# A change to a kernel

A Trainium2 kernel in raw Bass. Each change is traced through the code before it is run; then its result is given, and at the end why.

## The inputs

The reference program's inputs, by name, type and shape:

~~~text
L0_attn_hidden_states: float32 [1, 1024, 512]
L0_attn_qkv_w: float32 [12288, 512]
L0_attn_out_w: float32 [512, 4096]
L0_attn_gate_w: float32 [4096, 512]
L0_attn_norm_w: float32 [4096]
L0_ffn_w1: float32 [1376, 512]
L0_ffn_w3: float32 [1376, 512]
L0_ffn_w2: float32 [512, 1376]
L0_ffn_lora_A1: float32 [16, 512]
L0_ffn_lora_B1: float32 [1376, 16]
L0_ffn_lora_A3: float32 [16, 512]
L0_ffn_lora_B3: float32 [1376, 16]
L0_ffn_lora_A2: float32 [16, 1376]
L0_ffn_lora_B2: float32 [512, 16]
L1_attn_w_qkv: float32 [1536, 512]
L1_attn_q_ln_w: float32 [512]
L1_attn_q_ln_b: float32 [512]
L1_attn_k_ln_w: float32 [512]
L1_attn_k_ln_b: float32 [512]
L1_attn_w_out: float32 [512, 512]
L1_ffn_inter_w: float32 [512, 2048]
L1_ffn_inter_b: float32 [2048]
L1_ffn_output_w: float32 [2048, 512]
L1_ffn_output_b: float32 [512]
~~~

## The kernel

This version passes the check below. Parts that the changes do not touch are left out, as marked.

~~~python
import concourse.bass as bass
from concourse import mybir
from contextlib import ExitStack
F32 = mybir.dt.float32
F32R = mybir.dt.float32r
BF16 = mybir.dt.bfloat16
ALU = mybir.AluOpType
ACT = mybir.ActivationFunctionType
AX = mybir.AxisListType
P = 128
T = 1024
NT = T // P
D = 512
KT = D // P
BANK = 512
# ... lines 16 to 24 left out
LR = 96
LORA_SCALE = 2.0
H1, DH1 = 32, 16
CLIP = 8.0
F1 = 2048
NF1 = F1 // P
def split_hi(engine, hi, src):
    return engine.tensor_scalar(hi, src, 1.0, 0.0, ALU.mult, ALU.add)
# ... lines 33 to 60 left out
        nc.vector.tensor_tensor(b["xh_l"][:, :, t * P:(t + 1) * P],
                                b["ps"][:, t, :].rearrange("p (k q) -> p k q", k=KT),
                                b["xh_h"][:, :, t * P:(t + 1) * P], ALU.subtract).then_inc(s("ln_lo"), 1)
# ... lines 64 to 72 left out
    nc.gpsimd.tensor_scalar(b["shift"][:, one], b["meanvar"][:, t, 0:1], b["rstd"][:, one], -1.0, ALU.mult, ALU.mult
                            ).then_inc(s("ln_shift"), 1)
# ... lines 75 to 91 left out
            last = nc.tensor.transpose(b["ps"][:, t, k * P:(k + 1) * P], b["xn"][:, t % 2, k * P:(k + 1) * P],
                                       b["ident"][:, :])
        last.then_inc(s("ln_transposed"), 1)
def mm3(nc, out, w_hi, w_lo, x_hi, x_lo, start, stop):
    nc.tensor.matmul(out, w_hi, x_hi, start=start, stop=False)
    nc.tensor.matmul(out, w_hi, x_lo, start=False, stop=False)
    return nc.tensor.matmul(out, w_lo, x_hi, start=False, stop=stop)
def stage_attention0(nc, top, x_dram, wqkgv, wout, cst_dram, normw_dram):
    ctx = ExitStack()
    with ctx:
        def sb(name, shape, dt=F32):
            return ctx.enter_context(nc.sbuf_tensor(f"a0_{name}", shape, dt))
        s = Sems(nc, ctx, "a0")
        ps = ctx.enter_context(nc.psum_tensor("a0_ps", [P, 8, BANK], F32))
# ... lines 106 to 109 left out
        xh_h, xh_l = sb("xh_h", [P, KT, T], F32R), sb("xh_l", [P, KT, T], F32R)
        raw = sb("raw", [P, W4 + 512])
        w_h, w_l = sb("w_h", [P, G4, W4], F32R), sb("w_l", [P, G4, W4], F32R)
# ... lines 113 to 117 left out
        qT, kT, qdT = sb("qT", [P, T]), sb("kT", [P, T]), sb("qdT", [P, T])
# ... lines 119 to 132 left out
        ident = top["ident"]
        heads_of = lambda ap: ap.rearrange("p (c q) -> p c q", c=NC)
        block = ctx.enter_context(nc.Block())
        PROJ = [0, 7, 10, 13]
        Q_UNIT, K_UNIT, G_UNIT = [0, 1, 0, 1], [1, 0, 1, 0], [0, 1, 0, 1]
        @block.sync
        def _(sp):
# ... lines 140 to 174 left out
        def _(pool):
# ... lines 176 to 225 left out
        def _(act):
# ... lines 227 to 259 left out
        def _(dve):
# ... lines 261 to 346 left out
        def _(pe):
# ... lines 348 to 407 left out
            def score(n, first):
                pe.wait_ge(s("k_ready"), n + 1)
                if not first:
                    pe.wait_ge(s("state_done"), n)
                for c in range(NC):
                    q = slice(c * P, (c + 1) * P)
                    last = nc.tensor.transpose(TU[:, q], kT[:, q], ident[:, :])
                last.then_inc(s("keys_turned"), 1)
                if not first:
                    pe.wait_ge(s("gated"), n)
                for c in range(NC):
                    q = slice(c * P, (c + 1) * P)
                    last = nc.tensor.matmul(SC[:, q], kT[:, q], qT[:, q], start=True, stop=True)
                last.then_inc(s("scores_done"), 1)
# ... lines 422 to 478 left out
def stage_ffn0(nc, top, w1_dram, w3_dram, w2_dram, lora_a_dram, lora_b2_dram):
    ctx = ExitStack()
    with ctx:
        def sb(name, shape, dt=F32):
            return ctx.enter_context(nc.sbuf_tensor(f"f0_{name}", shape, dt))
        s = Sems(nc, ctx, "f0")
        ps = ctx.enter_context(nc.psum_tensor("f0_ps", [P, 8, BANK], F32))
        H1, H3, DELTA, OUT = ps[:, 0, :], ps[:, 1, :], ps[:, 2, :], 4
        xh_h, xh_l = sb("xh_h", [P, KT, T], F32R), sb("xh_l", [P, KT, T], F32R)
        WC = 512 + P
        raw = {w: sb(f"raw{w}", [P, WC]) for w in (1, 3, 2)}
        w_h = {w: sb(f"w{w}_h", [P, WC], F32R) for w in (1, 3, 2)}
        w_l = {w: sb(f"w{w}_l", [P, 512], F32R) for w in (1, 3, 2)}
# ... lines 492 to 496 left out
        low = sb("low", [LR, 2, T])
# ... lines 498 to 503 left out
        block = ctx.enter_context(nc.Block())
# ... lines 505 to 507 left out
        w_dram = {1: w1_dram, 3: w3_dram, 2: w2_dram}
        FREED = {1: "w1_split", 3: "w3_split", 2: "w2_merged"}
        @block.sync
        def _(sp):
# ... lines 512 to 523 left out
        def _(pool):
# ... lines 525 to 571 left out
            def turn(step):
                split_a2(step)
                split(1, step + 1)
                split_w2(step)
                split(3, step + 1)
# ... lines 577 to 582 left out
        def _(act):
# ... lines 584 to 596 left out
        def _(dve):
# ... lines 598 to 632 left out
        def _(pe):
# ... lines 634 to 683 left out
                    step(f + n0, half, False, False)
            out(False, True, 2 * NF0)
def stage_attention1(nc, top, a):
    ctx = ExitStack()
# ... lines 688 to 700 stand in the diff
            return ctx.enter_context(nc.sbuf_tensor(f"a1q_{name}", shape, dt))
        s = Sems(nc, ctx, "a1q")
        ps = ctx.enter_context(nc.psum_tensor("a1q_ps", [P, 8, BANK], F32))
# ... lines 704 to 720 stand in the diff
            for c in range(3):
                if c:
# ... lines 723 to 730 stand in the diff
                pool.wait_ge(s("raw_in"), 16 * c + 16)
                for k in tiles:
                    w = slice(k * D, (k + 1) * D)
                    split_hi(nc.gpsimd, w_h[:, c % 2, w], raw[:, w]).then_inc(s("w_hi"), 1)
# ... lines 735 to 737 left out
            def moments(m):
                r = slice(m % R, m % R + 1)
                pool.wait_ge(s("stats"), m + 1)
                nc.gpsimd.tensor_scalar(ve[:, r], mv[:, m % R, 1:2], 1.0, EPS, ALU.mult, ALU.add).then_inc(s("ve"), 1)
                pool.wait_ge(s("ve"), m + 1)
                nc.gpsimd.tensor_tensor(rs[:, r], ve[:, r], top["neg_half"][:, 0:1], ALU.pow).then_inc(s("rs"), 1)
# ... lines 744 to 812 stand in the diff
                    ln_tensor(nc, pe, s, b, (FIRST,))
                pe.wait_ge(s("w_split"), k + 1)
                for m in range(FIRST):
                    if k == 0:
                        pe.wait_ge(s("ln_lo"), m + 1)
                    part(m, k)
            for m in range(FIRST, 3 * NT):
# ... lines 820 to 832 stand in the diff
PAIRS = H1 // 2
# ... lines 834 to 900 stand in the diff
            return ctx.enter_context(nc.sbuf_tensor(f"a1h_{name}", shape, dt))
        s = Sems(nc, ctx, "a1h")
        ps = ctx.enter_context(nc.psum_tensor("a1h_ps", [P, 8, BANK], F32))
        S = [ps[:, 2 * i:2 * i + 2, :] for i in range(2)]
        M = [ps[:, 4 + i, :] for i in range(3)]
# ... lines 906 to 919 stand in the diff
        osb = [sb(f"osb{i}", [P, BANK]) for i in range(2)]
# ... lines 921 to 1000 stand in the diff
                width = STEPS[n][2]
                skip = max(0, 2 * P - width)
                nc.scalar.activation(pr[n % SLOTS][:, 2 * i:2 * i + 2, 0:width], S[at % 2][:, :, skip:skip + width],
                                     ACT.Exp, scale=0.25).then_inc(s("score_taken"), 1)
            def take_output(g, half):
                act.wait_ge(s("values_done"), NS * g + (4, NS)[half])
                if g:
                    act.wait_ge(s("max_made"), MAX_AT[("out", g - 1, half)] + 1)
                nc.scalar.copy(osb[half][:, :], O).then_inc(s("o_taken"), 1)
# ... lines 1010 to 1029 stand in the diff
            nc.vector.memset(O, 0.0).then_inc(s("o_clear"), 1)
# ... lines 1031 to 1043 stand in the diff
                        out=masked[:, at % 3, 0:width], in0=M[at % 3][:, 0:width], in1=mask[:, BANK - width:],
                        scale=-1.0, scalar=BIG, op0=ALU.add, op1=ALU.min, accum_out=to).then_inc(s("max_taken"), 1)
                else:
                    nc.vector.tensor_reduce(to, M[at % 3][:, 0:width], AX.X, ALU.max, negate=True
                                            ).then_inc(s("max_taken"), 1)
                if k == NP - 1:
                    dve.wait_ge(s("max_taken"), at + 1)
                    nc.vector.tensor_tensor(mx[p % 2][:, :].rearrange("p (h t) -> p h t", h=2), mx2[p % 2][:, :, :, 0],
                                            mx2[p % 2][:, :, :, 1], ALU.min).then_inc(s("combined"), 1)
            def max_row(p):
                at = MAX_AT[("row", p)]
                dve.wait_ge(s("max_made"), at + 1)
                if p >= 2:
                    dve.wait_ge(s(f"max_in{(p - 2) % SETS}"), 32 * ((p - 2) // SETS + 1))
                nc.vector.tensor_copy(crow[p % 2][:, :], M[at % 3][0:2 * NT, 0:P]).then_inc(s("max_taken"), 1)
            def output(g, half):
                at = MAX_AT[("out", g, half)]
                dve.wait_ge(s("max_made"), at + 1)
                rows = M[at % 3].rearrange("p (t h d) -> p t h d", t=4, h=4)
                if g or half:
                    dve.wait_ge(s("max_taken"), MAX_AT[("out", g, 0) if half else ("out", g - 1, 1)] + 1)
                nc.vector.reciprocal(rsum[:, :, :, :], rows[:, :, :, DH1:V1]).then_inc(s("rsum_ready"), 1)
# ... lines 1066 to 1069 left out
                                        ).then_inc(s("max_taken"), 1)
            def pieces(p, k0, k1):
                for k in range(k0, k1 if p < PAIRS else k0):
                    maximum(p, k)
            pieces(0, 0, NP)
# ... lines 1075 to 1122 stand in the diff
                for h in range(2):
                    rows = slice(ROWS * h, ROWS * (h + 1))
                    last = nc.tensor.matmul(out[:, h, 0:w], KTs[p % SETS][rows, kt * P:(kt + 1) * P],
                                            QT[p % SETS][rows, q0 + width - w:q0 + width], start=True,
                                            stop=not (steepest and kt * P == q0))
                if steepest and kt * P == q0:
                    if n == 0:
                        pe.wait_ge(s("later_ready"), 2)
                    for h in range(2):
                        last = nc.tensor.matmul(out[:, h, w - width:w - width + P], identb[:, :], laterb[:, :],
                                                start=False, stop=True)
                last.then_inc(s("score_made"), 1)
# ... lines 1135 to 1141 stand in the diff
                w = max(width, 2 * P)
                nc.tensor.matmul(out[:, 0:w], QT[p % SETS][rows, t * P:(t + 1) * P],
                                 KTs[p % SETS][rows, c * BANK:c * BANK + w], start=True, stop=True
                                 ).then_inc(s("max_made"), 1)
            def max_row(p):
                at = MAX_AT[("row", p)]
                pe.wait_ge(s("combined"), p + 1)
                out = max_bank(at)
# ... lines 1150 to 1169 stand in the diff
                                            stop=n == 3 or n == NS - 1, tile_position=(0, 32 * j))
                last.then_inc(s("values_done"), 1)
            def pieces(p, k0, k1):
                for k in range(k0, k1 if p < PAIRS else k0):
                    piece(p, k)
# ... lines 1175 to 1218 stand in the diff
            output(QUADS - 1, 1)
def attention1_out(nc, top, attn, w_dram):
    ctx = ExitStack()
    with ctx:
        def sb(name, shape, dt=F32):
            return ctx.enter_context(nc.sbuf_tensor(f"a1o_{name}", shape, dt))
        s = Sems(nc, ctx, "a1o")
        ps = ctx.enter_context(nc.psum_tensor("a1o_ps", [P, 8, BANK], F32))
        t_h, t_l = sb("t_h", [P, KT, T], F32R), sb("t_l", [P, KT, T], F32R)
        raw = sb("raw", [P, KT * D])
        w_h, w_l = sb("w_h", [P, KT * D], F32R), sb("w_l", [P, KT * D], F32R)
        x = top["x"]
        block = ctx.enter_context(nc.Block())
        bank = lambda t: ps[:, t, :].rearrange("p (k q) -> p k q", k=KT)
        @block.sync
        def _(sp):
            for k in range(KT):
                w = slice(k * D, (k + 1) * D)
                sp.dma_start(raw[:, w], w_dram[:, w]).then_inc(s(f"raw_in{k}"), 16)
        @block.gpsimd
        def _(pool):
            for k in range(KT):
                w = slice(k * D, (k + 1) * D)
                pool.wait_ge(s(f"raw_in{k}"), 16)
                split_hi(nc.gpsimd, w_h[:, w], raw[:, w]).then_inc(s("w_hi"), 1)
                pool.wait_ge(s("w_hi"), k + 1)
                nc.gpsimd.tensor_tensor(w_l[:, w], raw[:, w], w_h[:, w], ALU.subtract).then_inc(s("w_split"), 1)
        @block.scalar
        def _(act):
            for t in range(NT):
                act.wait_ge(s("turned"), t + 1)
                nc.scalar.copy(t_h[:, :, t * P:(t + 1) * P], bank(t)).then_inc(s("hi"), 1)
        @block.vector
        def _(dve):
            for t in range(NT):
                dve.wait_ge(s("hi"), t + 1)
                nc.vector.tensor_tensor(t_l[:, :, t * P:(t + 1) * P], bank(t), t_h[:, :, t * P:(t + 1) * P],
                                        ALU.subtract).then_inc(s("lo"), 1)
            for t in range(NT):
                dve.wait_ge(s("out_done"), t + 1)
                nc.vector.tensor_tensor(x[:, t, :], x[:, t, :], ps[:, t, :], ALU.add).then_inc(s("added"), 1)
            dve.wait_ge(s("added"), NT)
        @block.tensor
        def _(pe):
# ... lines 1263 to 1267 left out
            def part(t, k):
                q, w = slice(t * P, (t + 1) * P), slice(k * D, (k + 1) * D)
                return mm3(nc, ps[:, t, :], t_h[:, k, q], t_l[:, k, q], w_h[:, w], w_l[:, w], k == 0, k == KT - 1)
# ... lines 1271 to 1280 left out
def stage_ffn1(nc, top, w1_dram, w2_dram, b1_dram, b2_dram, out_dram):
    ctx = ExitStack()
    with ctx:
        def sb(name, shape, dt=F32):
            return ctx.enter_context(nc.sbuf_tensor(f"f1_{name}", shape, dt))
        s = Sems(nc, ctx, "f1")
        ps = ctx.enter_context(nc.psum_tensor("f1_ps", [P, 8, BANK], F32))
        OUT = 4
        xh_h, xh_l = sb("xh_h", [P, KT, T], F32R), sb("xh_l", [P, KT, T], F32R)
        raw = {w: sb(f"raw{w}", [P, 2, 512]) for w in (1, 2)}
        w_h = {w: sb(f"w{w}_h", [P, 2, 512], F32R) for w in (1, 2)}
        w_l = {w: sb(f"w{w}_l", [P, 2, 512], F32R) for w in (1, 2)}
# ... lines 1293 to 1298 left out
        block = ctx.enter_context(nc.Block())
        w_dram = {1: w1_dram, 2: w2_dram}
        PAIRS = NF1 // 2
        @block.sync
        def _(sp):
# ... lines 1304 to 1321 left out
        def _(pool):
# ... lines 1323 to 1348 left out
        def _(act):
# ... lines 1350 to 1364 left out
        def _(dve):
# ... lines 1366 to 1386 left out
        def _(pe):
# ... lines 1388 to 1407 left out
            for half in range(2):
# ... lines 1409 to 1417 left out
                else:
                    ln_tensor(nc, pe, s, b, range(6, NT))
                    pe.wait_ge(s("ln_lo"), NT)
# ... lines 1421 to 1426 left out
def program(nc, a, out):
    ctx = ExitStack()
    with ctx:
        def sb(name, shape, dt=F32):
            return ctx.enter_context(nc.sbuf_tensor(name, shape, dt))
        top = {
# ... lines 1433 to 1441 left out
def decays():
    import numpy as np
    base = 1.0 / 2.0 ** (8.0 / H0)
# ... lines 1445 to 1447 left out
    for h in range(H0):
# ... lines 1449 to 1452 left out
        c[h, :, 2 * P + 1] = np.exp(-slope[h] * P)
    return c.astype(np.float32).reshape(NG, G4, P, CST)
def alibi():
    import numpy as np
# ... lines 1457 to 1473 stand in the diff
    qkv = f["L0_attn_qkv_w"].reshape(NG, G4, 3, DH0, KT, P)
    gate = f["L0_attn_gate_w"].reshape(NG, G4, DH0, KT, P)
    across = lambda w: w.transpose(0, 1, 4, 3, 2).reshape(NG, G4, P, 512)
    v = qkv[:, :, 2].transpose(0, 3, 4, 1, 2).reshape(NG, KT, P, 512)
# ... lines 1478 to 1480 left out
        for at in (0, 32, 64):
# ... lines 1482 to 1486 left out
        return np.concatenate([t, lb], axis=-1)
# ... lines 1488 to 1490 left out
    return {
        "f0_w1": hidden_tiles(f["L0_ffn_w1"], f["L0_ffn_lora_B1"]),
        "f0_w3": hidden_tiles(f["L0_ffn_w3"], f["L0_ffn_lora_B3"]),
        "f0_w2": np.concatenate([w2, a2], axis=-1),
# ... lines 1495 to 1501 stand in the diff
        "f1_w2": f["L1_ffn_output_w"].reshape(NF1, P, D),
        "f1_b1": f["L1_ffn_inter_b"].reshape(NF1, P).T,
        "f1_b2": f["L1_ffn_output_b"].reshape(1, D),
        "x_in": f["L0_attn_hidden_states"].reshape(T, D),
# ... lines 1506 to 1524 left out
~~~

## The check

Each version is built for the chip and then run in the instruction-level simulator with its race detector on. The run must end, and the outputs must be finite and agree with the reference within bounds. A version can fail by a data race, a semaphore race, a deadlock, NaN or inf, wrong values, a read of memory that it has not written, or a refusal by the build. The simulator fills memory that was never written with NaN and refuses most reads of bytes that still belong to an earlier tile. The race detector takes semaphore waits and drains, with what follows from them, as order. Queue order serves between TensorE's matmuls and transposes, except in the row-tile case below; on another engine it does not order a compute instruction's write after an earlier compute instruction's read, whatever the distance. It also counts as data races, when nothing orders them, two engines on one PSUM bank and 32-partition quadrant, reads included; two matmuls from different row tiles of one tiling mode into one bank and quadrant; and two Pool instructions in which different Q7 cores both read or both write the same 16 partitions, the cores being counted from each operand's start partition. A wait on an engine's compute instruction covers its earlier compute instructions. Most reads of SBUF or PSUM bytes last written under another tensor's name are refused, padding included.

## Change 1, to the kernel above

~~~diff
--- before.py
+++ after.py
@@ -688,13 +688,15 @@
     with ctx:
         def sb(name, shape, dt=F32):
             return ctx.enter_context(nc.sbuf_tensor(f"a1_{name}", shape, dt))
-        q1, k1 = sb("q1", [P, NT, D]), sb("k1", [P, NT, D])
+        turned = {n: sb(n, [P, KT, T], F32R) for n in ("q_h", "q_l", "k_h", "k_l")}
         v1 = sb("v1", [P, NT, H1, DH1 + 1])
-        attention1_qkv(nc, top, q1, k1, v1, a["a1_wqkv"], a["a1_ln"])
+        attention1_qkv(nc, top, turned, v1, a["a1_wqkv"], a["a1_ln"])
         attn = sb("attn", [P, NT, D])
-        attention1_heads(nc, top, q1, k1, v1, attn, a)
+        attention1_heads(nc, top, turned, v1, attn, a)
         attention1_out(nc, top, attn, a["a1_wout"])
-def attention1_qkv(nc, top, q1, k1, v1, w_dram, ln_dram):
+TURNS = [(m, 8 * c + 4 * half, b) for c, half, m in ((0, 0, 7), (0, 1, 10), (1, 0, 14), (1, 1, 18)) for b in range(KT)]
+TURNS = [(m + b // 2, first, b) for m, first, b in TURNS]
+def attention1_qkv(nc, top, turned, v1, w_dram, ln_dram):
     ctx = ExitStack()
     with ctx:
         def sb(name, shape, dt=F32):
@@ -704,17 +706,23 @@
         xh_h, xh_l = sb("xh_h", [P, KT, T], F32R), sb("xh_l", [P, KT, T], F32R)
         raw = sb("raw", [P, KT * D])
         w_h, w_l = sb("w_h", [P, 2, KT * D], F32R), sb("w_l", [P, 2, KT * D], F32R)
-        wb = sb("wb", [P, 4, D])
-        R = 4
+        wb = sb("wb", [P, 4, KT])
+        R = 8
         FIRST = 3
+        PROJ = 6
         cl = sb("cl", [P, R, D])
+        full = sb("full", [P, 2, BANK])
         st, mv = sb("st", [P, R, 6]), sb("mv", [P, R, 2])
         ve, rs, sh = sb("ve", [P, R]), sb("rs", [P, R]), sb("sh", [P, R])
         b = dict(top, ps=ps, xh_h=xh_h, xh_l=xh_l, xn=sb("xn", [P, 2, D]))
         block = ctx.enter_context(nc.Block())
         QK = 2 * NT
-        def whole(m):
-            return (q1, k1)[m // NT][:, m % NT, :]
+        def units(m):
+            return [u for u, (at, _, _) in enumerate(TURNS) if at == m]
+        def target(u, part):
+            _, first, feature = TURNS[u]
+            c, t = first // NT, first % NT
+            return turned["qk"[c] + part][:, feature, t * P:t * P + BANK]
         by_head = lambda ap: ap.rearrange("p (h d) -> p h d", h=H1)
         @block.sync
         def _(sp):
@@ -723,8 +731,7 @@
                     sp.wait_ge(s("w_split"), KT * c)
                 sp.dma_start(raw[:, :], w_dram[c]).then_inc(s("raw_in"), 16)
                 if c == 0:
-                    for i in range(4):
-                        sp.dma_start(wb[:, i, :], ln_dram[i:i + 1, :].to_broadcast([P, D])).then_inc(s("wb_in"), 16)
+                    sp.dma_start(wb[:, :, :], ln_dram).then_inc(s("wb_in"), 16)
         @block.gpsimd
         def _(pool):
             def split(c, tiles=range(KT)):
@@ -744,69 +751,99 @@
                 pool.wait_ge(s("rs"), m + 1)
                 nc.gpsimd.tensor_scalar(sh[:, r], mv[:, m % R, 0:1], rs[:, r], -1.0, ALU.mult, ALU.mult
                                         ).then_inc(s("sh"), 1)
-            def scale(m):
-                pool.wait_ge(s("normed"), m + 1)
-                nc.gpsimd.tensor_tensor(cl[:, m % R, :], cl[:, m % R, :], wb[:, 2 * (m // NT), :], ALU.mult
-                                        ).then_inc(s("scaled"), 1)
+            def low(u):
+                pool.wait_ge(s("turned_hi"), u + 1)
+                pool.wait_ge(s("full"), u + 1)
+                nc.gpsimd.tensor_tensor(target(u, "_l"), full[:, u % 2, :], target(u, "_h"), ALU.subtract
+                                        ).then_inc(s("turned_lo"), 1)
             for t in range(NT):
                 ln_gpsimd(nc, pool, s, b, t)
                 if FIRST - 1 <= t < FIRST - 1 + KT:
                     split(0, (t - FIRST + 1,))
             split(1)
-            pool.wait_ge(s("wb_in"), 64)
-            for m in range(QK + 1):
-                if m < QK:
-                    moments(m)
-                if m >= 1:
-                    scale(m - 1)
-                if m == 3:
+            for m in range(QK):
+                moments(m)
+                for u in units(m):
+                    low(u)
+                if m == 8:
                     pool.wait_ge(s("proj_done"), NT)
                     split(2)
+            for m in range(QK, 3 * NT):
+                for u in units(m):
+                    low(u)
         @block.scalar
         def _(act):
             ln_scalar(nc, act, s, b)
-            for m in range(QK):
-                r = m % R
-                act.wait_ge(s("sh"), m + 1)
-                nc.scalar.activation(cl[:, r, :], cl[:, r, :], ACT.Identity, bias=sh[:, r:r + 1],
-                                     scale=rs[:, r:r + 1]).then_inc(s("normed"), 1)
+            def high(u):
+                _, first, feature = TURNS[u]
+                c = first // NT
+                act.wait_ge(s("turned"), u + 1)
+                if u == 0:
+                    act.wait_ge(s("wb_in"), 16)
+                nc.scalar.activation(target(u, "_h"), ps[:, PROJ + u % 2, :], ACT.Identity,
+                                     bias=wb[:, 2 * c + 1, feature:feature + 1], scale=wb[:, 2 * c, feature:feature + 1]
+                                     ).then_inc(s("turned_hi"), 1)
+            for m in range(3 * NT):
+                for u in units(m):
+                    high(u)
+                if m < QK:
+                    r = m % R
+                    act.wait_ge(s("sh"), m + 1)
+                    nc.scalar.activation(cl[:, r, :], cl[:, r, :], ACT.Identity, bias=sh[:, r:r + 1],
+                                         scale=rs[:, r:r + 1]).then_inc(s("normed"), 1)
         @block.vector
         def _(dve):
             nc.vector.memset(v1[:, :, :, DH1:DH1 + 1], 1.0).then_inc(s("ones"), 1)
             ln_vector(nc, dve, s, b)
-            dve.wait_ge(s("wb_in"), 64)
-            def shift(m):
-                dve.wait_ge(s("scaled"), m + 1)
-                nc.vector.tensor_tensor(whole(m), cl[:, m % R, :], wb[:, 2 * (m // NT) + 1, :], ALU.add
-                                        ).then_inc(s("shifted"), 1)
+            def whole(u):
+                _, first, feature = TURNS[u]
+                c = first // NT
+                dve.wait_ge(s("turned"), u + 1)
+                if u == 0:
+                    dve.wait_ge(s("wb_in"), 16)
+                if u >= 2:
+                    dve.wait_ge(s("turned_lo"), u - 1)
+                nc.vector.tensor_scalar(full[:, u % 2, :], ps[:, PROJ + u % 2, :], wb[:, 2 * c, feature:feature + 1],
+                                        wb[:, 2 * c + 1, feature:feature + 1], ALU.mult, ALU.add
+                                        ).then_inc(s("full"), 1)
             for m in range(3 * NT):
                 r = m % R
                 dve.wait_ge(s("proj_done"), m + 1)
                 if m < QK:
                     if m >= R:
-                        dve.wait_ge(s("shifted"), m - R + 1)
-                    nc.vector.tensor_scalar(cl[:, r, :], ps[:, m % 8, :], CLIP, -CLIP, ALU.min, ALU.max
+                        dve.wait_ge(s("turned"), sum(first < m - R + 1 for _, first, _ in TURNS))
+                    nc.vector.tensor_scalar(cl[:, r, :], ps[:, m % PROJ, :], CLIP, -CLIP, ALU.min, ALU.max
                                             ).then_inc(s("clipped"), 1)
                     dve.wait_ge(s("clipped"), m + 1)
                     nc.vector.bn_stats(st[:, r, :], cl[:, r, :]).then_inc(s("st"), 1)
                     dve.wait_ge(s("st"), m + 1)
                     nc.vector.bn_aggr(mv[:, r, :], st[:, r, :]).then_inc(s("stats"), 1)
                 else:
-                    nc.vector.tensor_scalar(v1[:, m % NT, :, 0:DH1], by_head(ps[:, m % 8, :]), CLIP, -CLIP,
+                    nc.vector.tensor_scalar(v1[:, m % NT, :, 0:DH1], by_head(ps[:, m % PROJ, :]), CLIP, -CLIP,
                                             ALU.min, ALU.max).then_inc(s("clipped"), 1)
-                if 2 <= m < QK + 2:
-                    shift(m - 2)
-            dve.wait_ge(s("shifted"), QK)
+                for u in units(m):
+                    whole(u)
             dve.wait_ge(s("clipped"), 3 * NT)
             dve.wait_ge(s("ones"), 1)
         @block.tensor
         def _(pe):
             def part(m, k):
                 c, t, w = m // NT, slice((m % NT) * P, (m % NT + 1) * P), slice(k * D, (k + 1) * D)
-                last = mm3(nc, ps[:, m % 8, :], xh_h[:, k, t], xh_l[:, k, t], w_h[:, c % 2, w], w_l[:, c % 2, w],
+                last = mm3(nc, ps[:, m % PROJ, :], xh_h[:, k, t], xh_l[:, k, t], w_h[:, c % 2, w], w_l[:, c % 2, w],
                            k == 0, k == KT - 1)
                 if k == KT - 1:
                     last.then_inc(s("proj_done"), 1)
+            def turn(u):
+                _, first, feature = TURNS[u]
+                pe.wait_ge(s("normed"), first + 4)
+                if u >= 2:
+                    pe.wait_ge(s("turned_hi"), u - 1)
+                    pe.wait_ge(s("full"), u - 1)
+                for i in range(4):
+                    last = nc.tensor.transpose(ps[:, PROJ + u % 2, i * P:(i + 1) * P],
+                                               cl[:, (first + i) % R, feature * P:(feature + 1) * P],
+                                               top["ident"][:, :])
+                last.then_inc(s("turned"), 1)
             ln_tensor(nc, pe, s, b, range(FIRST))
             for k in range(KT):
                 if k == KT - 1:
@@ -820,13 +857,18 @@
                 if m < NT:
                     ln_tensor(nc, pe, s, b, range(m + 1, min(m + 2, NT)))
                     pe.wait_ge(s("ln_lo"), m + 1)
-                else:
+                if m >= NT:
                     pe.wait_ge(s("w_split"), KT * (m // NT + 1))
-                    pe.wait_ge(s("clipped"), m - 7)
+                if m >= PROJ:
+                    pe.wait_ge(s("clipped"), m - PROJ + 1)
                 for k in range(KT):
                     part(m, k)
+                if m == NT - 1:
+                    pe.wait_ge(s("ln_lo"), NT)
+                for u in units(m):
+                    turn(u)
 AUG = 16
-MAXROW = 4
+MAXROW = 2
 ROWS = AUG + 3 * DH1
 BIG = 1e30
 QUADS = H1 // 4
@@ -834,67 +876,60 @@
 STEPS = [(kt, kt * P, BANK - kt * P) for kt in range(4)]
 STEPS += [(kt, max(BANK, kt * P), T - max(BANK, kt * P)) for kt in range(NT)]
 NS = len(STEPS)
-PIECES = [(t, 0, (t + 1) * P, True) for t in range(4)]
-for _t in range(4, NT):
-    PIECES += [(_t, 0, BANK, False), (_t, 1, (_t - 3) * P, True)]
+PIECES = [(4, 0, BANK, False), (0, 0, P, True), (5, 0, BANK, False), (4, 1, P, True),
+          (6, 0, BANK, False), (1, 0, 2 * P, True), (7, 0, BANK, False), (5, 1, 2 * P, True),
+          (3, 0, BANK, True), (2, 0, 3 * P, True), (7, 1, BANK, True), (6, 1, 3 * P, True)]
 PIECES = [(h, *piece) for piece in PIECES for h in range(2)]
 NP = len(PIECES)
+AHEAD = 8
 def counted():
-    score_at, max_at = {}, {}
-    def score(*item):
-        score_at[item] = len(score_at)
-    def turned(p):
-        if p < PAIRS:
-            score("k", p)
-            score("q", p)
+    at = {}
+    def count(*item):
+        at[item] = len(at)
     def pieces(p, k0, k1):
         for k in range(k0, k1 if p < PAIRS else k0):
-            max_at[(p, k)] = len(max_at)
-    def other(*item):
-        max_at[item] = len(max_at)
-    for p in range(3):
-        turned(p)
+            count(p, k)
     pieces(0, 0, NP)
     pieces(1, 0, 2)
-    other("row", 0)
+    count("row", 0)
     pieces(1, 2, NP)
+    pieces(2, 0, 2)
+    count("row", 1)
+    pieces(2, 2, AHEAD)
     for g in range(QUADS):
-        for n in range(NS):
-            score(g, n, 0)
-            if n == 0:
-                turned(2 * g + 3)
-            score(g, n, 1)
-            if n == 7:
-                turned(2 * g + 4)
         p, q = 2 * g + 2, 2 * g + 3
-        pieces(p, 0, 2)
-        other("row", 2 * g + 1)
-        pieces(p, 2, 18)
+        pieces(p, AHEAD, 16)
         if g:
-            other("out", g - 1, 1)
-        pieces(p, 18, NP)
+            count("out", g - 1, 1)
+        pieces(p, 16, NP)
         pieces(q, 0, 2)
         if p < PAIRS:
-            other("row", p)
-        pieces(q, 2, 10)
-        other("out", g, 0)
-        pieces(q, 10, NP)
-    other("out", QUADS - 1, 1)
-    return score_at, max_at
-SCORE_AT, MAX_AT = counted()
+            count("row", p)
+        pieces(q, 2, 8)
+        count("out", g, 0)
+        pieces(q, 8, NP)
+        pieces(q + 1, 0, 2)
+        if q < PAIRS:
+            count("row", q)
+        pieces(q + 1, 2, AHEAD)
+    count("out", QUADS - 1, 1)
+    return at
+MAX_AT = counted()
 def paced(g):
-    first = MAX_AT[("row", 2 * g + 1)] - (2 if g < QUADS - 1 else 0)
-    last = MAX_AT[("row", 2 * g + 3)] - 2 if g < QUADS - 2 else MAX_AT[("row", 2 * g + 3)] if g < QUADS - 1 else len(MAX_AT) - 1
-    worth = [PIECES[i[1]][3] + 80 if isinstance(i[0], int) else 300 for i in list(MAX_AT)[first:last]]
-    marks = [sum(worth[:i]) / sum(worth) for i in range(len(worth))]
-    length = 2 * sum(2 * n + 100 for _, _, n in STEPS)
-    upto, now = [], 1500
+    if g == QUADS - 1:
+        return [0] * 2 + [1] * 9 + [2] * 13
+    items = list(MAX_AT)
+    first = MAX_AT[(2 * g + 2, AHEAD)]
+    last = MAX_AT[(2 * g + 4, AHEAD)] if g < QUADS - 2 else MAX_AT[("row", 2 * g + 3)] + 1
+    worth = [PIECES[i[1]][3] + 70 if isinstance(i[0], int) else 350 for i in items[first:last]]
+    length = sum(2 * n + 100 for _, _, n in STEPS) * 2
+    upto, now = [], 0
     for _, _, n in STEPS:
         for _ in range(2):
             now += 2 * n + 100
-            upto.append(sum(m * length < now for m in marks))
-    return upto[:-1] + [len(marks)]
-def attention1_heads(nc, top, q1, k1, v1, attn, a):
+            upto.append(sum(sum(worth[:i]) * length < now * sum(worth) for i in range(len(worth))))
+    return upto
+def attention1_heads(nc, top, turned, v1, attn, a):
     ctx = ExitStack()
     with ctx:
         def sb(name, shape, dt=F32):
@@ -906,14 +941,15 @@
         O = ps[:, 7, :]
         V1 = DH1 + 1
         SETS, SLOTS = 5, 4
-        qs, ks = [[sb(f"{n}s{i}", [P, NT, 2, ROWS]) for i in range(2)] for n in ("q", "k")]
         QT, KTs = [[sb(f"{n}T{i}", [P, T], F32R) for i in range(SETS)] for n in ("Q", "K")]
         pr = [sb(f"pr{i}", [P, 4, BANK]) for i in range(SLOTS)]
-        steep = sb("steep", [P, H1, 4])
+        kslope, qslope = sb("kslope", [2 * H1, T], F32R), sb("qslope", [P, T], F32R)
+        KBASE, QBASE = 3 * H1, 3 * H1 + AUG
+        raw = [attn[:, 2 * i:2 * i + 2, :].rearrange("p t d -> p (t d)") for i in range(2)]
         mask = sb("mask", [P, BANK])
         later = sb("later", [P, P])
         identb, laterb = sb("identb", [P, P], BF16), sb("laterb", [P, P], BF16)
-        masked = sb("masked", [P, 3, BANK])
+        masked = sb("masked", [P, 3, BANK], BF16)
         mx2 = [sb(f"mx2_{i}", [P, 2, NT, 2]) for i in range(2)]
         mx = [sb(f"mx{i}", [P, 2 * NT]) for i in range(2)]
         crow = [sb(f"crow{i}", [2 * NT, P], F32R) for i in range(2)]
@@ -921,80 +957,74 @@
         rsum = sb("rsum", [P, 4, 4, 1])
         ident = top["ident"]
         block = ctx.enter_context(nc.Block())
-        last_tile = lambda g: (12 * g + 4, 12 * g + 12)
-        def taken(g, half):
-            return 2 * g + half + 1
+        def score_at(g, n, i):
+            return 2 * NS * g + 2 * n + i
         @block.sync
         def _(sp):
-            for i in range(2):
-                sp.dma_start(qs[i][:, :, :, 0:AUG], a["a1_q_aug"]).then_inc(s(f"aug_in{i}"), 16)
-                sp.dma_start(ks[i][:, :, :, 0:AUG], a["a1_k_aug"]).then_inc(s(f"aug_in{i}"), 16)
-                if i == 0:
-                    sp.dma_start(steep[:, :, :], a["a1_steep"]).then_inc(s("steep_in"), 16)
-            sp.dma_start(mask[:, :], a["a1_mask"]).then_inc(s("mask_in"), 16)
-            sp.dma_start(later[:, :], a["a1_later"]).then_inc(s("later_in"), 16)
-            for p in range(PAIRS):
+            def stack(p):
+                if p >= PAIRS:
+                    return
+                if p >= SETS:
+                    g, i = divmod(p - SETS, 2)
+                    sp.wait_ge(s("score_made"), score_at(g, NS - 1, i) + 1)
+                    sp.wait_ge(s("max_made"), MAX_AT[(p - SETS, NP - 1)] + 1)
+                landed = s(f"stack_in{p % SETS}")
+                for h in range(2):
+                    kT, qT = KTs[p % SETS].bitcast(F32), QT[p % SETS].bitcast(F32)
+                    block, first = divmod((2 * p + h) * DH1, P)
+                    rows = slice(first, first + DH1)
+                    at = [ROWS * h + AUG + n * DH1 for n in range(4)]
+                    for n, (k, q) in enumerate((("k_h", "q_h"), ("k_l", "q_h"), ("k_h", "q_l"))):
+                        sp.dma_start(kT[at[n]:at[n + 1], :], turned[k].bitcast(F32)[rows, block, :]).then_inc(landed, 16)
+                        sp.dma_start(qT[at[n]:at[n + 1], :], turned[q].bitcast(F32)[rows, block, :]).then_inc(landed, 16)
+                    if p == 0 and h == 0:
+                        sp.wait_ge(s("slopes_round"), 2)
+                    e, r = 2 * p + h, ROWS * h
+                    if p < SETS:
+                        sp.dma_start(kT[r:r + AUG, :], qslope.bitcast(F32)[KBASE:KBASE + AUG, :]).then_inc(s("base_in"), 16)
+                        sp.dma_start(qT[r:r + AUG, :], qslope.bitcast(F32)[QBASE:QBASE + AUG, :]).then_inc(s("base_in"), 16)
+                        sp.wait_ge(s("base_in"), 32 * e + 32)
+                    sp.dma_start(kT[r + 3:r + 5, :], kslope.bitcast(F32)[2 * e:2 * e + 2, :]).then_inc(landed, 16)
+                    sp.dma_start(qT[r:r + 3, :], qslope.bitcast(F32)[3 * e:3 * e + 3, :]).then_inc(landed, 16)
+            def max_row(p):
                 sp.wait_ge(s("max_taken"), MAX_AT[("row", p)] + 1)
                 for h in range(2):
                     row = ROWS * h + MAXROW
                     sp.dma_start(QT[p % SETS][row:row + 1, :].bitcast(F32).rearrange("o (t q) -> o t q", t=NT),
                                  crow[p % 2][NT * h:NT * h + NT, :].bitcast(F32)).then_inc(s(f"max_in{p % SETS}"), 16)
+            sp.dma_start(raw[0][:, :], a["a1_qslope"]).then_inc(s("slope_in"), 16)
+            sp.dma_start(raw[1][0:2 * H1, :], a["a1_kslope"]).then_inc(s("slope_in"), 16)
+            stack(0)
+            sp.dma_start(mask[:, :], a["a1_mask"]).then_inc(s("mask_in"), 16)
+            sp.dma_start(later[:, :], a["a1_later"]).then_inc(s("later_in"), 16)
+            for p in range(1, SETS):
+                stack(p)
+            max_row(0)
+            max_row(1)
+            for g in range(QUADS - 1):
+                max_row(2 * g + 2)
+                stack(2 * g + 5)
+                max_row(2 * g + 3)
+                stack(2 * g + 6)
         @block.gpsimd
         def _(pool):
-            def gather(p):
-                i = p % 2
-                if p >= 2:
-                    pool.wait_ge(s("score_made"), SCORE_AT[("q", p - 2)] + 1)
-                else:
-                    pool.wait_ge(s(f"aug_in{i}"), 32)
-                cols = slice(p * 2 * DH1, (p + 1) * 2 * DH1)
-                q = q1[:, :, cols].rearrange("p t (h d) -> p t h d", h=2)
-                k = k1[:, :, cols].rearrange("p t (h d) -> p t h d", h=2)
-                part = lambda tile, n: tile[i][:, :, :, AUG + n * DH1:AUG + (n + 1) * DH1]
-                split_hi(nc.gpsimd, part(ks, 0).bitcast(F32R), k).then_inc(s("k_hi"), 1)
-                split_hi(nc.gpsimd, part(ks, 2).bitcast(F32R), k).then_inc(s("gathered"), 1)
-                split_hi(nc.gpsimd, part(qs, 0).bitcast(F32R), q).then_inc(s("q_hi"), 1)
-                split_hi(nc.gpsimd, part(qs, 1).bitcast(F32R), q).then_inc(s("gathered"), 1)
-                heads = slice(2 * p, 2 * p + 2)
-                if p == 0:
-                    pool.wait_ge(s("steep_in"), 16)
-                for n in range(2):
-                    nc.gpsimd.tensor_copy(ks[i][:, :, :, 2 * n + 1], steep[:, None, heads, 2 + n].to_broadcast([P, NT, 2])
-                                          ).then_inc(s("gathered"), 1)
-                    nc.gpsimd.tensor_copy(qs[i][:, :, :, 2 * n], steep[:, None, heads, n].to_broadcast([P, NT, 2])
-                                          ).then_inc(s("gathered"), 1)
-                pool.wait_ge(s("k_hi"), p + 1)
-                nc.gpsimd.tensor_tensor(part(ks, 1), k, part(ks, 0), ALU.subtract).then_inc(s("gathered"), 1)
-                pool.wait_ge(s("q_hi"), p + 1)
-                nc.gpsimd.tensor_tensor(part(qs, 2), q, part(qs, 0), ALU.subtract).then_inc(s("gathered"), 1)
             def select(g, n, i):
-                pool.wait_ge(s("score_taken"), SCORE_AT[(g, n, i)] + 1)
+                pool.wait_ge(s("score_taken"), score_at(g, n, i) + 1)
                 tri = pr[n % SLOTS][:, 2 * i:2 * i + 2, 0:P]
                 nc.gpsimd.affine_select(tri, tri, [[0, 2], [1, P]], ALU.is_ge, 0.0, base=0, channel_multiplier=-1
                                         ).then_inc(s("selected"), 1)
-            for p in range(4):
-                gather(p)
+            pool.wait_ge(s("slope_in"), 32)
+            split_hi(nc.gpsimd, qslope[:, :], raw[0]).then_inc(s("slopes_round"), 1)
+            split_hi(nc.gpsimd, kslope[:, :], raw[1][0:2 * H1, :]).then_inc(s("slopes_round"), 1)
+            pool.wait_ge(s("slopes_round"), 2)
             for g in range(QUADS):
-                for n in range(4):
-                    for i in range(2):
-                        select(g, n, i)
-                for p in (2 * g + 4, 2 * g + 5):
-                    if p < PAIRS:
-                        gather(p)
-                for n in range(8, NS):
+                for n in (0, 1, 2, 3, 8, 9, 10, 11):
                     for i in range(2):
                         select(g, n, i)
         @block.scalar
         def _(act):
-            def turned(p):
-                if p < PAIRS:
-                    for kind, tiles in (("k", KTs), ("q", QT)):
-                        at = SCORE_AT[(kind, p)]
-                        act.wait_ge(s("score_made"), at + 1)
-                        nc.scalar.copy(tiles[p % SETS][:, :], S[at % 2].rearrange("p a b -> p (a b)")
-                                       ).then_inc(s("score_taken"), 1)
             def exp(g, n, i):
-                at = SCORE_AT[(g, n, i)]
+                at = score_at(g, n, i)
                 act.wait_ge(s("score_made"), at + 1)
                 if NS * g + n >= SLOTS:
                     act.wait_ge(s("values_done"), NS * g + n - SLOTS + 1)
@@ -1010,20 +1040,14 @@
             nc.scalar.copy(identb[:, :], ident[:, :]).then_inc(s("later_ready"), 1)
             act.wait_ge(s("later_in"), 16)
             nc.scalar.copy(laterb[:, :], later[:, :]).then_inc(s("later_ready"), 1)
-            for p in range(3):
-                turned(p)
             for g in range(QUADS):
                 for n in range(NS):
                     exp(g, n, 0)
-                    if n == 0:
-                        turned(2 * g + 3)
-                    exp(g, n, 1)
                     if n == 1 and g:
                         take_output(g - 1, 1)
                     if n == 5:
                         take_output(g, 0)
-                    if n == 7:
-                        turned(2 * g + 4)
+                    exp(g, n, 1)
             take_output(QUADS - 1, 1)
         @block.vector
         def _(dve):
@@ -1031,13 +1055,14 @@
             for i in range(2):
                 nc.vector.memset(mx2[i][:, :, :, :], BIG).then_inc(s("mx2_clear"), 1)
             dve.wait_ge(s("mx2_clear"), 2)
-            dve.wait_ge(s("mask_in"), 16)
             def maximum(p, k):
                 at = MAX_AT[(p, k)]
                 h, t, c, width, diagonal = PIECES[k]
                 dve.wait_ge(s("max_made"), at + 1)
                 if k == 0 and p >= 2:
                     dve.wait_ge(s("combined"), p - 1)
+                if k == 0 and p == 0:
+                    dve.wait_ge(s("mask_in"), 16)
                 to = mx2[p % 2][:, h, t, c:c + 1]
                 if diagonal:
                     nc.vector.tensor_tensor_reduce(
@@ -1075,48 +1100,41 @@
             pieces(1, 0, 2)
             max_row(0)
             pieces(1, 2, NP)
+            pieces(2, 0, 2)
+            max_row(1)
+            pieces(2, 2, AHEAD)
             for g in range(QUADS):
                 p, q = 2 * g + 2, 2 * g + 3
-                pieces(p, 0, 2)
-                max_row(2 * g + 1)
-                pieces(p, 2, 18)
+                pieces(p, AHEAD, 16)
                 if g:
                     output(g - 1, 1)
-                pieces(p, 18, NP)
+                pieces(p, 16, NP)
                 pieces(q, 0, 2)
                 if p < PAIRS:
                     max_row(p)
-                pieces(q, 2, 10)
+                pieces(q, 2, 8)
                 output(g, 0)
-                pieces(q, 10, NP)
+                pieces(q, 8, NP)
+                pieces(q + 1, 0, 2)
+                if q < PAIRS:
+                    max_row(q)
+                pieces(q + 1, 2, AHEAD)
             output(QUADS - 1, 1)
         @block.tensor
         def _(pe):
             pe.wait_ge(s("o_clear"), 1)
-            def score_slot(at):
-                if at >= 2:
-                    pe.wait_ge(s("score_taken"), at - 1)
-                return S[at % 2]
             def max_bank(at):
                 if at >= 3:
                     pe.wait_ge(s("max_taken"), at - 2)
                 return M[at % 3]
-            def turn(p):
-                if p >= PAIRS:
-                    return
-                pe.wait_ge(s("gathered"), 8 * p + 8)
-                for kind, src in (("k", ks), ("q", qs)):
-                    out = score_slot(SCORE_AT[(kind, p)])
-                    for t in range(NT):
-                        last = nc.tensor.transpose(out[:, t // 4, (t % 4) * P:(t % 4 + 1) * P],
-                                                   src[p % 2][:, t, :, :].rearrange("p h c -> p (h c)"), ident[:, :])
-                    last.then_inc(s("score_made"), 1)
             def score(g, n, i):
                 p = 2 * g + i
                 if n == 0:
                     pe.wait_ge(s(f"max_in{p % SETS}"), 32 * (p // SETS + 1))
-                at = SCORE_AT[(g, n, i)]
-                out = score_slot(at)
+                at = score_at(g, n, i)
+                if at >= 2:
+                    pe.wait_ge(s("score_taken"), at - 1)
+                out = S[at % 2]
                 kt, q0, width = STEPS[n]
                 w = max(width, 2 * P)
                 steepest = g == 0
@@ -1135,7 +1153,7 @@
             def piece(p, k):
                 at = MAX_AT[(p, k)]
                 if k == 0:
-                    pe.wait_ge(s("score_taken"), SCORE_AT[("q", p)] + 1)
+                    pe.wait_ge(s(f"stack_in{p % SETS}"), 256 * (p // SETS + 1))
                 out = max_bank(at)
                 h, t, c, width, _ = PIECES[k]
                 rows = slice(ROWS * h, ROWS * (h + 1))
@@ -1150,20 +1168,20 @@
                 nc.tensor.transpose(out[0:2 * NT, 0:P], mx[p % 2][:, :], ident[:, :]).then_inc(s("max_made"), 1)
             def output(g, half):
                 at = MAX_AT[("out", g, half)]
-                pe.wait_ge(s("o_taken"), taken(g, half))
+                pe.wait_ge(s("o_taken"), 2 * g + half + 1)
                 out = max_bank(at)
                 for t in range(4):
                     last = nc.tensor.transpose(out[:, t * P:(t + 1) * P], osb[half][:, t * P:(t + 1) * P], ident[:, :])
                 last.then_inc(s("max_made"), 1)
             def values(g, n):
                 kt, q0, width = STEPS[n]
-                pe.wait_ge(s("score_taken"), SCORE_AT[(g, n, 1)] + 1)
+                pe.wait_ge(s("score_taken"), score_at(g, n, 1) + 1)
                 if n < 4 or n >= 8:
                     pe.wait_ge(s("selected"), 16 * g + 2 * (n if n < 4 else n - 4) + 2)
                 if n == 4:
-                    pe.wait_ge(s("o_taken"), taken(g, 0))
+                    pe.wait_ge(s("o_taken"), 2 * g + 1)
                 elif n == 0 and g:
-                    pe.wait_ge(s("o_taken"), taken(g - 1, 1))
+                    pe.wait_ge(s("o_taken"), 2 * g)
                 for j in range(4):
                     last = nc.tensor.matmul(O[32 * j:32 * j + V1, BANK - width:BANK], v1[:, kt, 4 * g + j, :],
                                             pr[n % SLOTS][:, j, 0:width], start=kt == 0,
@@ -1175,44 +1193,44 @@
                     yield
             def maxima(g):
                 p, q = 2 * g + 2, 2 * g + 3
-                yield from pieces(p, 0, 2)
-                yield max_row(2 * g + 1)
-                yield from pieces(p, 2, 18)
+                yield from pieces(p, AHEAD, 16)
                 if g:
                     yield output(g - 1, 1)
-                yield from pieces(p, 18, NP)
+                yield from pieces(p, 16, NP)
                 yield from pieces(q, 0, 2)
                 if p < PAIRS:
                     yield max_row(p)
-                yield from pieces(q, 2, 10)
+                yield from pieces(q, 2, 8)
                 yield output(g, 0)
-                yield from pieces(q, 10, NP)
-            turn(0)
-            turn(1)
+                yield from pieces(q, 8, NP)
+                yield from pieces(q + 1, 0, 2)
+                if q < PAIRS:
+                    yield max_row(q)
+                yield from pieces(q + 1, 2, AHEAD)
             for k in range(NP):
                 piece(0, k)
             piece(1, 0)
             piece(1, 1)
             max_row(0)
-            turn(2)
             for k in range(2, NP):
                 piece(1, k)
+            piece(2, 0)
+            piece(2, 1)
+            max_row(1)
+            for k in range(2, AHEAD):
+                piece(2, k)
             for g in range(QUADS):
                 made, strand = 0, maxima(g)
                 for u, upto in enumerate(paced(g)):
                     n, i = u // 2, u % 2
                     score(g, n, i)
-                    if u == 0:
-                        turn(2 * g + 3)
-                    for _ in range(upto - made):
-                        next(strand)
-                    made = upto
                     if i == 0 and n >= 2:
                         values(g, n - 2)
                     elif i == 0 and g:
                         values(g - 1, NS - 2 + n)
-                    if u == 15:
-                        turn(2 * g + 4)
+                    for _ in range(upto - made):
+                        next(strand)
+                    made = upto
                 assert next(strand, "over") == "over"
             for n in (NS - 2, NS - 1):
                 values(QUADS - 1, n)
@@ -1457,17 +1475,18 @@
     slopes = (1.0 / 2.0 ** (np.arange(1, H1 + 1) * (8.0 / H1))).astype(np.float32)
     hi = (slopes.view(np.uint32) & np.uint32(0xFFFFF000)).view(np.float32)
     lo = slopes - hi
-    steep = np.stack([4 * hi, 4 * lo, -4 * hi, -4 * lo], axis=-1)
-    n, t = np.arange(P), np.arange(NT)
-    q_aug, k_aug = np.zeros((2, P, NT, 2, AUG), np.float32)
-    q_aug[..., 1] = q_aug[..., 3] = (P * t)[None, :, None]
-    k_aug[..., 0] = k_aug[..., 2] = (P * t[None, :] + n[:, None])[:, :, None]
-    k_aug[..., MAXROW] = 1.0
+    pos = np.arange(T, dtype=np.float32)
+    steep = np.repeat(np.stack([4 * hi, 4 * lo, 0 * hi], axis=1).reshape(3 * H1, 1), T, axis=1)
+    base = np.zeros((2, AUG, T), np.float32)
+    base[0, 0], base[0, 1], base[0, MAXROW] = pos, pos, 1.0
+    base[1, 3], base[1, 4] = pos // P * P, pos // P * P
+    n = np.arange(P)
     mask = np.zeros((P, BANK), np.float32)
     mask[:, BANK - P:] = np.where(n[None, :] > n[:, None], -BIG, 0.0)
-    return {"a1_q_aug": q_aug, "a1_k_aug": k_aug, "a1_mask": mask,
-            "a1_later": np.where(n[:, None] > n[None, :], -BIG, 0.0).astype(np.float32),
-            "a1_steep": np.broadcast_to(steep.astype(np.float32)[None], (P, H1, 4))}
+    return {"a1_qslope": np.concatenate([steep, base.reshape(2 * AUG, T)]).astype(np.float32),
+            "a1_kslope": np.repeat(np.stack([-4 * hi, -4 * lo], axis=1).reshape(2 * H1, 1), T, axis=1).astype(np.float32),
+            "a1_mask": mask,
+            "a1_later": np.where(n[:, None] > n[None, :], -BIG, 0.0).astype(np.float32)}
 def arrange(inputs):
     import numpy as np
     f = {k: np.asarray(v) for k, v in inputs.items()}
@@ -1495,7 +1514,7 @@
         "f0_lora_a": np.stack(lora_a, axis=1),
         "f0_lora_b2": stacked(f["L0_ffn_lora_B2"].T, LR),
         "a1_wqkv": f["L1_attn_w_qkv"].T.reshape(KT, P, 3, D).transpose(2, 1, 0, 3).reshape(3, P, KT * D),
-        "a1_ln": np.stack([f[f"L1_attn_{n}"] for n in ("q_ln_w", "q_ln_b", "k_ln_w", "k_ln_b")]),
+        "a1_ln": np.stack([f[f"L1_attn_{n}"].reshape(KT, P).T for n in ("q_ln_w", "q_ln_b", "k_ln_w", "k_ln_b")], axis=1),
         "a1_wout": f["L1_attn_w_out"].T.reshape(KT, P, D).transpose(1, 0, 2).reshape(P, KT * D),
         **alibi(),
         "f1_w1": f["L1_ffn_inter_w"].reshape(KT, P, NF1, P).transpose(2, 1, 0, 3).reshape(NF1, P, 512),
~~~

### Trace

1. Hunks in order.
   - `stage_attention1`: `q1`, `k1` give way to four F32R tensors `turned`.
   - `TURNS` is added (16 units).
   - qkv buffers: `wb` shrinks, `R` goes from 4 to 8, `PROJ = 6`, and `full` is new.
   - qkv DMA: one `wb_in` load.
   - qkv Pool: `low(u)` replaces `scale`. ACT gains `high(u)`. DVE's `whole(u)` replaces `shift`. PE gains `turn(u)` into banks 6 and 7.
   - `MAXROW`, `PIECES`, `counted` and `paced` are rewritten.
   - heads: `qs`, `ks`, `steep` go; `kslope`, `qslope` and `raw` (a view of `attn`) come; `masked` becomes BF16.
   - heads SP: `stack(p)` fills `KTs`/`QT` by DMA; Pool's `gather` and the Q/K turns through `S` are removed.
   - heads DVE and PE: new piece order with `AHEAD = 8`.
   - host: slopes and `a1_ln` are re-laid.

2. `TURNS` by hand. It gives u0,u1 at m=7; u2,u3 at 8; u4,u5 at 10; u6,u7 at 11; u8,u9 at 14; u10,u11 at 15; u12,u13 at 18; u14,u15 at 19. Each unit turns four tiles from `first` for one feature block into bank `6 + u % 2`.

3. Do LN transposes, which use bank t up to 7, meet the turn banks? `turn(0)` is issued at m=7 after `pe.wait_ge(s("ln_lo"), NT)`, so bank 6 and 7 readers have finished. Projection m=6 reuses bank 0 after `clipped` 1. `ln_tensor` for t=7 is issued at m=6 before that wait, so DVE can finish its LN work. Closed.

4. Does `cl` with R=8 lock up? At m=8 DVE needs `turned` ≥ 4, since `first < 1` counts u0 to u3. PE turns u2 and u3 after part(8), needing `turned_hi` and `full` at 1 and 2, both from m=7. At m=12 the count is 8; u7 is turned at m=11. At m=15 it is still 8. u12 needs `normed` 16, which ACT gives at m=15. No cycle.

5. Who reads a turned bank? PE ends with `last.then_inc(s("turned"), 1)`. ACT's `high(u)` does `act.wait_ge(s("turned"), u + 1)` and reads `ps[:, PROJ + u % 2, :]`. DVE's `whole(u)` does `dve.wait_ge(s("turned"), u + 1)` and reads the same `ps[:, PROJ + u % 2, :]`. Is there an order between these two readers?
   - u=0: ACT waits `turned` 1 and `wb_in` 16. DVE waits `turned` 1 and `wb_in` 16. Both touch bank 6, all 128 partitions, and neither waits for the other.
   - u=2: DVE adds `turned_lo` ≥ 1, which follows `turned_hi` 1 and so covers only high(0). High(2) stays free beside whole(2).
   - u=15: `turned_lo` ≥ 14 covers units up to 13 only.
   - The other direction: `high` has no wait on `full`. Pool's `low` waits both `turned_hi` and `full`, but it comes after both reads and orders neither before the other.
   The Trainium skill's PSUM page says that ScalarE and VectorE on one bank and quadrant collide, reads against reads included. The check counts it as a data race. This happens at the first unit and at every later one.

6. Could an indirect order separate high(0) and whole(0)? Before whole(0) DVE has clipped m=7, on ACT's side only `normed` up to 7 can precede high(0). `normed`(7) comes after high(0) and high(1) in ACT's loop, but DVE waits on `normed` nowhere directly. `turned` 1 carries `normed` 4 only. No path exists.

7. Does another fault come earlier? Write after read on the bank: `turn(u)` for u ≥ 2 waits `turned_hi` and `full` at u−1, so both readers of unit u−2 are done. `full` is guarded by `turned_lo` u−1. These close.

8. The end of the qkv block has no wait for the last `turned_lo`. The heads block's DVE ends on `output(QUADS - 1, 1)`, which signals `max_taken` with no wait after it, and the following block uses a new semaphore set. Order across blocks therefore comes from the block's exit, not from these waits.

9. `stack` counts: per pair 2 × (6 + 2) × 16 = 256, which agrees with `256 * (p // SETS + 1)`. `base_in` climbs by 32 per head for e = 0 to 9 and is waited for each time, so the slope rows land over the base rows. For p=5 the reuse waits are score (0, 11, 0) and the last maximum of pair 0. `max_row(p)` follows `combined`, so the pieces have read `QT` by then. Sound.

10. `raw` in `attn` is read by Pool before `slopes_round` 2; DVE's first `output` follows scores that need `max_in`, the stack and hence that count. Closed.

11. `paced`: `out(g, 0)` stands at half the worth, 11596 of 23192, and so comes at u=12 (u=11 for g=0); `values(g, 3)` comes at u=10. The last group's list has 2+9+13 = 24 entries for two items. No deadlock.

12. Space in heads, bytes: 65536 + 17408 + 16384 + x 16384 + ident 512 + 40960 + 32768 + 8192 + 2048 + 1024 (later, `identb`, `laterb`) + 3072 + 384 + 1024 + 4096 + 64 = 209856, against about 208 KiB. The remaining entries of `top` are left out, so about 3,000 bytes must hold them; nothing printed exceeds that.

13. Host values: rows 3e to 3e+2 of `steep` hold 4hi, 4lo, 0, so row 2 adds nothing until the maximum arrives. Keys carry −4hi, −4lo at rows 3 and 4 against `pos // P * P`. This agrees with the earlier products.

14. Weighing. The ACT and DVE reads of banks 6 and 7 in step 5 are unordered on every schedule and come in the first turned unit. The tight space total is only a possibility. The forecast is a data race by PSUM bank conflict.

Verdict before the run: it fails with a data race (chance of passing: 5 in 100).

### Result

The version failed with a data race.

~~~text
PsumBankConflict: PSUM bank conflict (core 0): DVE READ(a1q_ps) and the earlier Activation READ(a1q_ps) both use PSUM bank 6, partitions 0-31, and nothing orders them: the earlier instruction is Activation instruction #240 and engine DVE is only synchronized with Activation instructions through #236.
Prior Instruction I-3797 : ACT Activation wait:S[a1q_wb_in]>=16 out=[dt.float32r@a1_q_h_set:[[4096, 128], [1, 512]]] in=[dt.float32@a1q_ps_set+3072:[[4096, 128], [1, 512]], dt.float32@a1q_wb_set+4:[[16, 128], [1, 1]], dt.float32@a1q_wb_set:[[16, 128], [1, 1]], 0] func=ActivationFunctionType.Identity  update:S[a1q_turned_hi]++1
Current Instruction I-3939 : DVE TensorScalarPtr wait:S[a1q_wb_in]>=16 out=[dt.float32@a1q_full_set:[[1024, 128], [1, 512]]] in=[dt.float32@a1q_ps_set+3072:[[4096, 128], [1, 512]], dt.float32@a1q_wb_set:[[16, 128], [1, 1]], dt.float32@a1q_wb_set+4:[[16, 128], [1, 1]]] op0=AluOpType.mult reverse0=False op1=AluOpType.add reverse1=False apply_transpose=False is_tensor_scalar_addr=False is_scalar_tensor_tensor=False is_tensor_tensor_scan=False negate_second_output=False  update:S[a1q_full]++1
~~~

## Trying a fix

Step 5 of the trace found this. In the message, Activation I-3797 (#240) is `high(0)` and DVE I-3939 is `whole(0)`. Both read `a1q_ps` bank 6, and DVE is synchronized with Activation only through #236. A repair must supply one reader's wait on the other; `turned_hi` already counts exactly that.

~~~diff
--- before.py
+++ after.py
@@ -799,5 +799,5 @@
                 _, first, feature = TURNS[u]
                 c = first // NT
-                dve.wait_ge(s("turned"), u + 1)
+                dve.wait_ge(s("turned_hi"), u + 1)
                 if u == 0:
                     dve.wait_ge(s("wb_in"), 16)
~~~

`whole(u)` now starts after `high(u)`, which itself waited for `turned`, so the transposes stay ordered too, for all 16 units. `high(u)` at step m needs only `sh` up to m and earlier `full` counts, never `full` of its own unit, so no cycle arises. No count or space changes. The remaining risk is a fault in the rewritten heads block, which the run never reached; its printed counts and reuse waits close. Chance of passing: 82 in 100.

The patched version passed the check.

The run confirms the cause: the race is gone, and the blocks behind it ran to the end (the patched version was not run on a chip). The wait cures the fault and gives up the overlap of the two reads of one bank; `whole(u)` now also comes after ACT's instructions before `high(u)`. No other printed place needs it. In the forecast, "needs only `sh` up to m and earlier `full` counts" is false: `high(u)` also waits for `turned`, and `high(0)` for `wb_in`. The words "must supply one reader's wait on the other" are too strict: with both reads on one engine, no two engines would meet on the bank.

## Why change 1 failed

The Trainium skill's PSUM page gives the deciding rule: ScalarE and VectorE may not be on one bank and quadrant at once, even if both only read. It reports `PSUM_COLLISION`, status 1004 and mostly wrong data for such reads, so the fault is real on a chip whenever the two reads overlap, and here nothing keeps them apart.

Before the change, DVE alone read the projections from PSUM, clipping them into `cl` or `v1`; normalising and scaling used SBUF. `attention1_out` shows the safe form: DVE waits `hi` before `bank(t)`.

The trace in hindsight. The forecast was right, by the true cause. Step 5 decided it, and step 6 gave the same `normed` 4 bound that the message shows as #236.

Step 11 is false in one place: "comes at u=12 (u=11 for g=0)". For g = 6 the list ends at row 15, the worth totals 20072, and 11596 × 20832 / 20072 is about 12035, between 11540 and 12664, so it comes at u = 13. For g = 7 the fixed list `[0] * 2 + [1] * 9 + [2] * 13` puts it at u = 11. Both are later than `values(g, 3)` at u = 10, so nothing locks.

Step 8 leans on the block's exit, which is not printed. The patched version also lacks those waits. Its pass settles steps 8, 11 and 13 for the simulator. The space doubt of step 12 was settled for the build when the failing version reached the simulator.

To carry over. When a change lets two engines use the same PSUM bank and 32-partition quadrant, check that one access is ordered after the other's completion, by a wait of its own or through a chain of waits; a shared wait on the producer does not order two readers, and two reads collide too.
